# A change to a kernel

A Trainium2 kernel in raw Bass. Each change is traced through the code before it is run; then its result is given, and at the end why.

## The inputs

From the reference program:

~~~python
kernel_name = 'mk_adaln_ffn_d4_seqx_r8_621cd3'
~~~

The reference program's inputs, by name, type and shape:

~~~text
x: float32 [4, 256, 256]
fside_BxSxS_0: float32 [4, 256, 256]
cond_512: float32 [4, 64]
L0_cond_w: float32 [256]
L0_cond_u: float32 [256]
L0_ffn_gate_weight: float32 [128, 256]
L0_ffn_gate_up_proj: float32 [48, 192, 256]
L0_ffn_down_proj: float32 [48, 256, 96]
L0_ffn_old_to_new: int32 [128]
L1_cond_w: float32 [256]
L1_cond_u: float32 [256]
L1_ffn_router_w: float32 [8, 256]
L1_ffn_wg: float32 [8, 256, 176]
L1_ffn_wu: float32 [8, 256, 176]
L1_ffn_wd: float32 [8, 176, 256]
L1_ffn_sg: float32 [256, 352]
L1_ffn_su: float32 [256, 352]
L1_ffn_sd: float32 [352, 256]
L2_cond_w: float32 [256]
L2_cond_u: float32 [256]
L2_ffn_gate_w: float32 [14, 256]
L2_ffn_cls_w: float32 [14, 256]
L2_ffn_extra_scale: float32 [14]
L2_ffn_extra_bias: float32 [14]
L2_ffn_wg: float32 [14, 176, 256]
L2_ffn_wu: float32 [14, 176, 256]
L2_ffn_wd: float32 [14, 256, 176]
L2_ffn_sg: float32 [352, 256]
L2_ffn_su: float32 [352, 256]
L2_ffn_sd: float32 [256, 352]
L3_cond_w: float32 [256]
L3_cond_u: float32 [256]
L3_ffn_gate_weight: float32 [16, 256]
L3_ffn_fc_up_blocks_scale: float32 [16, 16, 128]
L3_ffn_fc_up_global_scale: float32 [1]
L3_ffn_fc_down_blocks_scale: float32 [16, 8, 256]
L3_ffn_fc_down_global_scale: float32 [1]
L3_ffn_fc_up_qweights: int32 [16, 256, 128]
L3_ffn_fc_down_qweights: int32 [16, 128, 256]
~~~

## The kernel

This version passes the check below. Parts that the changes do not touch are left out, as marked.

~~~python
from contextlib import ExitStack
import concourse.bass as bass
from concourse import mybir
P = 128
NB, NT, C = 4, 256, 256
TOK = NB * NT
KT = C // P
HALF = TOK // 2
TT = TOK // P
TH = TT // 2
NL = 4
TD = 64
UNITS = KT * NB
HB = 4
E0, KEPT, CAP, I0 = 128, 48, 96, 96
E1, I1, SH1 = 8, 176, 352
E2, I2, SH2 = 14, 176, 352
E3, I3, GROUP = 16, 128, 16
EPS = 1e-20
CH0 = KEPT * I0 // P
CH = [CH0, -(-(E1 * I1 + SH1) // P), (E2 * I2 + SH2) // P, E3]
EG, AG, BG = 4, 32, 3
assert EG * AG == P and AG * BG == CAP and EG * I0 == BG * P
NGR = KEPT // EG
NCH = NGR * BG
NV = 5
MARK = -3e38
XG = 6
WKV_IN = [(UNITS, NGR), (UNITS + NGR, 5), (UNITS + NGR + 5, 7), (0, 0)]
assert sum(n for _, n in WKV_IN) == (NL - 1) * UNITS
HEAD = [0, 4, 4, 4]
C0 = [0] + [sum(CH[1:l]) for l in range(1, NL)]
S0 = [2 * c for c in C0]
GLU = C0[3]
KG = [0, 2 * (E1 + 1), 2 * (E2 + 1), 2 * E3]
UPC = 2 * KT * P
DN0 = UPC + P
WC = DN0 + C
GW = [E0, E1, 2 * E2, E3]
G0 = [sum(GW[:l]) for l in range(NL)]
NG = P // GROUP
QLOADS = 2 + KT + 1
# ... lines 43 to 45 left out
ALU = mybir.AluOpType
ACT = mybir.ActivationFunctionType
AX = mybir.AxisListType.X
def wait(eng, sem, value):
    if not isinstance(value, int) or value > 0:
        eng.wait_ge(sem, value)
def place(layer, k):
    if k < 4 or (k >= 2 * CH[layer] - 4 and layer < NL - 1):
        return k // 4 * 2 + k % 2, k % 4 // 2
    return k // 2, k % 2
FIRSTS = (0, 2)
def steps(eng, layer, body, behind=None, more=0):
    s0, c0, n, head = S0[layer], C0[layer], 2 * CH[layer], HEAD[layer] + more
    for k in range(head):
# ... lines 60 to 73 left out
def build(nc, xT, fT, cond, wu, o2n_row, o2n_col, gwT, rconst, gscale, wglu, wq, s_up, s_down, sel3,
          ident, tri, iota, out):
    with ExitStack() as ctx:
        def sb(name, shape, dt=F32):
            return ctx.enter_context(nc.sbuf_tensor(name, shape, dt))
        def sem(name):
            return ctx.enter_context(nc.semaphore(name))
        x = sb("x", [P, KT, TOK])
        cnd = sb("cnd", [P, KT, TOK])
        R = sb("R", [P, NL * UNITS, NT])
        fs = sb("fs", [P, UNITS, NT])
        ek = sb("ek", [P, UNITS, NT])
        ekv = sb("ekv", [P, UNITS, NT])
        fwd = sb("fwd", [P, 2, 2, NT])
        bwd = sb("bwd", [P, 2, 2, NT])
        dif = sb("dif", [P, 2, 2, NT])
# ... lines 90 to 100 left out
        gws = sb("gws", [P, KT, sum(GW)])
        v8 = sb("v8", [P, TT, 8])
        r8 = sb("r8", [P, 4, TT])
        rcs = sb("rcs", [P, 2, E2])
        gsc = sb("gsc", [P, 2])
        ident_s = sb("ident_s", [P, P])
        with ExitStack() as layer0:
            def sb0(name, shape, dt=F32):
                return layer0.enter_context(nc.sbuf_tensor(name, shape, dt))
            wup = sb0("wup", [P, 2, 2 * KT, BG * P])
            wdn = sb0("wdn", [I0, 2, EG, C])
            xg = sb0("xg", [P, XG, C])
            xT_g = sb0("xT_g", [P, 2, KT, EG, CAP])
# ... lines 114 to 116 left out
            L = sb0("L", [P, NCH, NV])
# ... lines 118 to 121 left out
            with ExitStack() as routing:
                def sbr(name, shape, dt=F32):
                    return routing.enter_context(nc.sbuf_tensor(name, shape, dt))
# ... lines 125 to 147 left out
                V = sbr("V", [P, 2, NV, TH, KEPT], BF16)
                B = sbr("B", [P, 2, BG, NV, TH, KEPT], BF16)
                A = sbr("A", [P, TH, KEPT, AG], BF16)
                M = sbr("M", [P, NCH * NV, EG])
# ... lines 152 to 169 left out
        ctab = nc.dram_tensor("ctab", (TOK, C), F32, kind="Internal").ap()
        y_ps = ctx.enter_context(nc.psum_tensor("y_ps", [P, KT, 2, HALF], F32))
        g_ps = ctx.enter_context(nc.psum_tensor("g_ps", [P, 2, HALF], F32))
        u_ps = ctx.enter_context(nc.psum_tensor("u_ps", [P, HALF], F32))
        r_ps = ctx.enter_context(nc.psum_tensor("r_ps", [P, 512], F32))
        in_x, in_te, in_wu = sem("in_x"), sem("in_te"), sem("in_wu")
        in_fs = [sem("in_fs0"), sem("in_fs1")]
# ... lines 177 to 184 left out
        w_deq_part, sum_ready = sem("w_deq_part"), sem("sum_ready")
# ... lines 186 to 195 left out
        ek_ready = sem("ek_ready")
        uk_ready, uk_more, euk_ready, wexp_ready = (sem("uk_ready"), sem("uk_more"), sem("euk_ready"),
                                                    sem("wexp_ready"))
        dif_ready, scan_ready, num_ready, R_ready = (sem("dif_ready"), sem("scan_ready"),
                                                     sem("num_ready"), sem("R_ready"))
        tables_ready, iota_ready = sem("tables_ready"), sem("iota_ready")
        gwt_done, gwn_ready, gwp_done, gwp_ready, miss_ready = (
            sem("gwt_done"), sem("gwn_ready"), sem("gwp_done"), sem("gwp_ready"), sem("miss_ready"))
        logits0_done, shifted, exp0_ready, chosen0, pos_done = (
            sem("logits0_done"), sem("shifted"), sem("exp0_ready"), sem("chosen0"), sem("pos_done"))
        V_ready, AB_ready, lists_done = sem("V_ready"), sem("AB_ready"), sem("lists_done")
        idx_ready, gate0_ready = sem("idx_ready"), sem("gate0_ready")
        ctok_turned, ctok_ready, ctab_in = sem("ctok_turned"), sem("ctok_ready"), sem("ctab_in")
# ... lines 209 to 216 left out
        BLOCKS = [(hf, m) for hf in range(2) for m in range(KT)]
        def blk(tensor, hf, m):
            return tensor[:, m, hf * HALF:(hf + 1) * HALF]
        def of_half(hf):
            return slice(hf * TT // 2, (hf + 1) * TT // 2)
        def batches(tensor, hf):
            return tensor[:, 0:UNITS, :].rearrange("p (k b) n -> p k (b n)", k=KT
                                                   )[:, :, hf * HALF:(hf + 1) * HALF]
        def half_units(hf, kt):
            return slice(kt * NB + hf * NB // 2, kt * NB + (hf + 1) * NB // 2)
        UNIT0 = [kt * NB + hf * NB // 2 + b for hf in range(2) for kt in range(KT) for b in range(NB // 2)]
        def unit(tensor, q):
            return tensor[:, bass.ds(q, 1), :].rearrange("p a n -> p (a n)")
        def unit_back(tensor, q):
            return unit(tensor, q)[:, ::-1]
        @block.sync
        def _(sp):
            def load_up(u, c, slot):
                wait(sp, up_lo_ready, u - 1)
                sp.dma_start(raw[:, slot, 0:DN0], wglu[bass.ds(c + CH0, 1), :, 0:DN0].rearrange("a p n -> p (a n)")
                             ).then_inc(raw_up_in[slot], 16)
            def load_down(u, c, slot):
                wait(sp, down_lo_ready, u - 1)
                sp.dma_start(raw[:, slot, DN0:WC],
                             wglu[bass.ds(c + CH0, 1), :, DN0:WC].rearrange("a p n -> p (a n)")
                             ).then_inc(raw_down_in[slot], 16)
            def load_pair(u):
                load_up(u + 1, u + 1, 1)
                load_down(u, u, 0)
                load_up(u + 2, u + 2, 0)
                load_down(u + 1, u + 1, 1)
            def load_group(g):
                s = g % 2
                wait(sp, u0_done, 2 * (g - 1))
                for j in range(BG):
                    sp.dma_start(wup[:, s, :, j * P:(j + 1) * P],
                                 wglu[g * BG + j, :, 0:UPC].rearrange("p (q n) -> p q n", n=P)
                                 ).then_inc(wup_in[s], 16)
                wait(sp, d0_done, BG * (g - 1))
                sp.dma_start(wdn[:, s, :, :],
                             wglu[g * BG:(g + 1) * BG, :, DN0:WC].rearrange("a p n -> (a p) n")
                             .rearrange("(e i) n -> i e n", i=I0)).then_inc(wdn_in[s], 16)
            sp.dma_start(batches(fs, 0), fT.rearrange("k p n -> p k n")[:, :, 0:HALF]).then_inc(in_fs[0], 16)
            sp.dma_start(te[:, :, :].rearrange("p b n -> p (b n)"), cond.to_broadcast([P, NB * TD])
                         ).then_inc(in_te, 16)
            sp.dma_start(wus[:, :, :, :].rearrange("p a b c -> p (a b c)"), wu).then_inc(in_wu, 16)
            sp.dma_start(batches(fs, 1), fT.rearrange("k p n -> p k n")[:, :, HALF:TOK]
                         ).then_inc(in_fs[1], 16)
            sp.dma_start(x[:, :, :], xT.rearrange("k p n -> p k n")).then_inc(in_x, 16)
            for dst, src in ((o2n_ci[:, :], o2n_col),
                             (rcs[:, :, :].rearrange("p a n -> p (a n)"),
                              rconst.to_broadcast([P, 2 * E2])),
                             (gsc[:, :], gscale.to_broadcast([P, 2])),
                             (ident_s[:, :], ident), (tri_s[:, :], tri), (iota_s[:, :], iota)):
                sp.dma_start(dst, src).then_inc(in_rc, 16)
            sp.dma_start(gws[:, :, :], gwT).then_inc(in_gw, 16)
            load_group(0)
            load_group(1)
            load_up(0, 0, 0)
            load_up(1, 1, 1)
            load_down(0, 0, 0)
            load_down(1, 1, 1)
            for hf in range(2):
                sp.wait_ge(ctok_ready, 2 * hf + 2)
                sp.dma_start(ctab.rearrange("(i p) c -> p i c", p=P)[:, of_half(hf), :], ctok[:, of_half(hf), :]
                             ).then_inc(ctab_in, 16)
# ... lines 283 to 305 left out
            with sp.Fori(1, E3 // 2) as i:
                for slot in range(2):
                    sp.wait_ge(up_hi_ready, i * 2 + (GLU + slot - 1))
                    load_q(i * 2 + slot, slot)
            for n, (hf, m) in enumerate(BLOCKS):
                sp.wait_ge(x_ready, (NL - 1) * len(BLOCKS) + n + 1)
                sp.dma_start(out[m, :, hf * HALF:(hf + 1) * HALF], blk(x, hf, m)).then_inc(out_done, 16)
            sp.wait_ge(out_done, 16 * len(BLOCKS))
        @block.tensor
        def _(pe):
            def split_mm(dst, w_at, rhs_hi, rhs_lo, start, stop):
                n = 0
                for slot, cols, k in w_at:
                    for w, r in ((w_hi, rhs_hi), (w_hi, rhs_lo), (w_lo, rhs_hi)):
                        n += 1
                        mm = pe.matmul(dst, w[:, slot, cols], r(k), start=start and n == 1,
                                       stop=stop and n == 3 * len(w_at), skip_group_check=True)
                return mm
            def up(layer, gs, c, k):
# ... lines 325 to 327 left out
                def col(j):
                    return slice(j * P, (j + 1) * P)
                def hi(kt):
                    return c_hi[:, kt, tok]
                def lo(kt):
                    return c_lo[:, kt, tok]
# ... lines 334 to 337 left out
                if layer < 3:
                    wait(pe, h_ready, gs - 1)
                elif k < 2:
                    pe.wait_ge(h_ready, S0[3])
                else:
                    pe.wait_ge(act_ready, gs - 1)
                split_mm(g_ps[:, par, :], [(slot, col(j), j) for j in range(KT)], hi, lo,
                         True, True).then_inc(g_ready, 1)
                if layer < 3:
                    wait(pe, t_ready, gs)
                    split_mm(u_ps[:, :], [(slot, col(KT + j), j) for j in range(KT)], hi, lo,
                             True, True).then_inc(u_ready, 1)
            def gate(layer, gs, c, k):
                off, hf = place(layer, k)
                par, slot = k % 2, off % 2
                tok = slice(hf * HALF, (hf + 1) * HALF)
                if k in FIRSTS:
                    pe.wait_ge(gates_ready, 2 * (layer - 1) + hf + 1)
                wait(pe, act_ready, gs + 1)
                if layer == 3:
                    wait(pe, h_ready, gs)
                pe.matmul(g_ps[:, par, :] if layer < 3 else u_ps[:, :],
                          w_hi[0:KG[layer], slot, UPC:DN0], gates[0:KG[layer], tok],
                          start=True, stop=True, skip_group_check=True).then_inc(gate_ready, 1)
            def down(layer, gs, c, k):
                off, hf = place(layer, k)
                slot, start = off % 2, k in FIRSTS
                if hf == 0:
                    pe.wait_ge(down_lo_ready, c + 1)
                def product(m, w, r, first=False):
                    return pe.matmul(y_ps[:, m, hf, :], w[:, slot, DN0 + m * P:DN0 + (m + 1) * P],
                                     r[:, k % HB, :], start=start and first, stop=False,
                                     skip_group_check=True)
# ... lines 371 to 378 left out
            def logits(layer, hf):
                pe.wait_ge(c_ready, 4 * layer + 2 * hf + 2)
                n = GW[layer]
                for i in range(TT)[of_half(hf)]:
                    for kt in range(KT):
                        mm = pe.matmul(y_ps[:, 0, 0, i * n:(i + 1) * n], cnd[:, kt, i * P:(i + 1) * P],
                                       gws[:, kt, G0[layer]:G0[layer] + n],
                                       start=kt == 0, stop=kt == KT - 1, skip_group_check=True)
                if hf == 1:
                    mm.then_inc(logits_ready, 1)
            def renumber_gate():
                pe.wait_ge(in_gw, 16)
                for kt in range(KT):
                    mm = pe.transpose(r_ps[:, kt * P:(kt + 1) * P], gws[:, kt, 0:E0], ident_s[:, :])
                mm.then_inc(gwt_done, 1)
                pe.wait_ge(tables_ready, 1)
                pe.matmul(u_ps[:, KT * KEPT:(KT + 1) * KEPT], ones16[:, :], remap16[:, :],
                          start=True, stop=True, skip_group_check=True)
                pe.wait_ge(gwn_ready, 1)
                for kt in range(KT):
                    mm = pe.matmul(u_ps[:, kt * KEPT:(kt + 1) * KEPT], gwn[:, kt * P:(kt + 1) * P], remap[:, :],
                                   start=True, stop=True, skip_group_check=True)
                mm.then_inc(gwp_done, 1)
            def logits0(hf):
                pe.wait_ge(c_ready, 2 * hf + 2)
                pe.wait_ge(gwp_ready, 1)
                for i in range(TT)[of_half(hf)]:
                    o = i % TH * KEPT
                    for kt in range(KT):
                        mm = pe.matmul(y_ps[:, 0, hf, o:o + KEPT], cnd[:, kt, i * P:(i + 1) * P],
                                       gwp[:, kt, :], start=kt == 0, stop=kt == KT - 1,
                                       skip_group_check=True)
                mm.then_inc(logits0_done, 1)
            def turn_c(hf):
                wait(pe, ctok_ready, 2 * hf)
                for n in range(TH // 2):
                    for j in range(2):
                        i = hf * TH + 2 * n + j
                        for kt in range(KT):
                            mm = pe.transpose(g_ps[:, n, j * C + kt * P:j * C + (kt + 1) * P],
                                              cnd[:, kt, i * P:(i + 1) * P], ident_s[:, :])
                    mm.then_inc(ctok_turned, 1)
            def positions(hf):
                pe.wait_ge(chosen0, hf + 1)
                for i in range(TT)[of_half(hf)]:
                    for j in range(i + 1):
                        o = i % TH * KEPT
                        mm = pe.matmul(y_ps[:, 1, hf, o:o + KEPT], (tri16 if j == i else ones16)[:, :],
                                       sel16[:, j, :], start=j == 0, stop=j == i, skip_group_check=True)
                mm.then_inc(pos_done, 1)
            def lists(hf):
                pe.wait_ge(AB_ready, hf + 1)
                n = BG * NV * EG
                for i in range(TT)[of_half(hf)]:
                    for g in range(NGR):
                        bank, o = (u_ps, r_ps)[g // (NGR // 2)], g % (NGR // 2) * n
                        mm = pe.matmul(bank[:, o:o + n].rearrange("p (k e) -> p k e", e=EG),
                                       A[:, i % TH, g * EG:(g + 1) * EG, :].rearrange("p e a -> p (e a)"),
                                       B[:, hf, :, :, i % TH, g * EG:(g + 1) * EG]
                                       .rearrange("p k v e -> p (k v) e"),
                                       start=i == 0 and g % (NGR // 2) == 0, stop=i == TT - 1,
                                       skip_group_check=True)
                mm.then_inc(lists_done, 1)
            def turn_x(g, b):
                j = g * BG + b
                pe.wait_ge(xg_in[j % XG], 16 * (j // XG + 1))
                wait(pe, xT_ready, j)
                for kt in range(KT):
                    mm = pe.transpose(r_ps[:, kt * P:(kt + 1) * P], xg[:, j % XG, kt * P:(kt + 1) * P],
                                      ident_s[:, :])
                mm.then_inc(xg_turned, 1)
            def up0(g, pair):
                s = g % 2
                if pair == 0:
                    pe.wait_ge(xT_ready, (g + 1) * BG)
                    pe.wait_ge(wup_in[s], 16 * BG * (g // 2 + 1))
                wait(pe, hT_ready, 2 * g + pair)
                bank = u_ps[0:I0, 0:4 * CAP].rearrange("p (e q n) -> p e q n", e=2, q=2)
                for e in range(2):
# ... lines 458 to 464 left out
            def down0(g):
# ... lines 466 to 468 left out
                for b in range(BG):
                    if b == 0:
                        wait(pe, o_lo_ready, BG * g - 1)
                    if b == 2:
                        wait(pe, o_lo_ready, BG * g)
                    for e in range(EG):
                        mm = pe.matmul(g_ps[e * AG:(e + 1) * AG, b // 2, b % 2 * C:(b % 2 + 1) * C],
# ... lines 476 to 478 left out
            def combine(g, b, hf):
                if hf == 0:
                    pe.wait_ge(o_lo_ready, g * BG + b + 1)
                    pe.wait_ge(P1_ready, g * BG + b + 1)
                first, last = g == b == 0, g == NGR - 1 and b == BG - 1
                for m in range(KT):
                    for n, o in enumerate((o_hi, o_lo)):
                        mm = pe.matmul(y_ps[:, m, hf, :], o[:, b, m * P:(m + 1) * P],
                                       P1[:, b, hf * HALF:(hf + 1) * HALF], start=first and n == 0,
                                       stop=last and n == 1, skip_group_check=True)
                return mm
            def combined(g, b):
                for hf in range(2):
                    mm = combine(g, b, hf)
                mm.then_inc(comb_done, 1)
            def turn(layer):
                pe.wait_ge(gcat_ready, layer)
                kg = KG[layer]
                for hf, bank in enumerate((r_ps[0:kg, :], y_ps[0:kg, 0, 1, :])):
                    for i in range(TT // 2):
                        mm = pe.transpose(bank[:, i * P:(i + 1) * P],
                                          gcat[:, hf * (TT // 2) + i, 0:kg].bitcast(F32), ident_s[:, :])
                    mm.then_inc(turned, 1)
            pe.wait_ge(in_rc, 6 * 16)
            renumber_gate()
            for hf in range(2):
                logits0(hf)
                turn_c(hf)
                positions(hf)
                lists(hf)
            for b in range(BG):
                turn_x(0, b)
            for g in range(NGR):
                for b in range(BG):
                    if g + 1 < NGR:
                        turn_x(g + 1, b)
# ... lines 515 to 556 left out
        def _(act):
            def up_hi(c, slot, glu):
                if glu:
                    act.wait_ge(raw_up_in[slot], (c - slot) * 8 + 16)
                    act.activation(w_hi[:, slot, 0:DN0], raw[:, slot, 0:DN0], ACT.Copy
                                   ).then_inc(up_hi_ready, 1)
                else:
                    act.wait_ge(w_deq, c - GLU + 1)
                    act.activation(w_hi[:, slot, 0:C], raw[:, slot, 0:C], ACT.Copy)
                    act.activation(w_hi[0:KG[3], slot, UPC:DN0], raw_sel[:, slot, :], ACT.Copy
                                   ).then_inc(up_hi_ready, 1)
            def first_up_hi(layer):
                for slot in range(2):
                    up_hi(C0[layer] + slot, slot, layer < 3)
            def down_hi(slot, c, glu):
                if glu:
                    act.wait_ge(raw_down_in[slot], (c - slot) * 8 + 16)
                act.activation(w_hi[:, slot, DN0:WC], raw[:, slot, DN0:WC], ACT.Copy
                               ).then_inc(down_hi_ready, 1)
            def sigmoid_x(layer, hf):
                for m in range(KT):
                    if layer:
                        act.wait_ge(x_ready, 4 * (layer - 1) + 2 * hf + m + 1)
                    elif hf == m == 0:
                        act.wait_ge(in_x, 16)
                    act.activation(blk(cnd, hf, m), blk(x, hf, m), ACT.Sigmoid).then_inc(sig_ready, 1)
            def split_c(layer, hf):
                for m in range(KT):
                    act.wait_ge(c_ready, 4 * layer + 2 * hf + m + 1)
                    act.activation(blk(c_hi, hf, m), blk(cnd, hf, m), ACT.Copy).then_inc(c_hi_ready, 1)
            def route_exp(hf):
                act.wait_ge(shifted, hf + 1)
                act.activation(ex0[:, of_half(hf), :], lg0[:, of_half(hf), :], ACT.Exp).then_inc(exp0_ready, 1)
            def route_rows(hf):
                act.wait_ge(chosen0, hf + 1)
                act.activation(V[:, hf, 0, :, :], sel16[:, of_half(hf), :], ACT.Copy, scale=row1[:, 0:1])
                for i in range(TH):
                    ins = act.activation(V[:, hf, 1, i, :], sel16[:, hf * TH + i, :], ACT.Copy,
                                         scale=float(P * (hf * TH + i)))
                ins.then_inc(V_ready, 1)
            def store_c(hf):
                for n in range(TH // 2):
                    act.wait_ge(ctok_turned, 2 * hf + n + 1)
                    i = hf * TH + 2 * n
                    act.activation(ctok[:, i:i + 2, :].rearrange("p i c -> p (i c)"), g_ps[:, n, :], ACT.Copy
                                   ).then_inc(ctok_ready, 1)
            def router_act(layer):
                n = GW[layer]
                if layer == 2:
                    act.wait_ge(logits_ready, layer)
                    scores = y_ps[:, 0, 0, 0:TT * n].rearrange("p (i e) -> p i e", i=TT)
                    act.activation(lg[:, :, E2:2 * E2], scores[:, :, E2:2 * E2], ACT.Silu
                                   ).then_inc(rexp, 1)
                    n = E2
                if layer == 3:
                    n = 2 * E3
                act.wait_ge(lgt, layer)
                act.activation(ex[:, :, 0:n], lg[:, :, 0:n], ACT.Exp).then_inc(rexp, 1)
            def gates_copy(layer, hf):
                act.wait_ge(turned, 2 * (layer - 1) + hf + 1)
                kg = KG[layer]
                bank = r_ps[0:kg, :] if hf == 0 else y_ps[0:kg, 0, 1, :]
                act.activation(gates[0:kg, hf * HALF:(hf + 1) * HALF], bank, ACT.Copy
                               ).then_inc(gates_ready, 1)
            def exp_uk(layer):
                act.wait_ge(uk_more, layer)
                e = R[:, layer * UNITS:(layer + 1) * UNITS, :]
                act.activation(e, e, ACT.Exp).then_inc(euk_ready, 1)
            def move_x(g, b):
                j = g * BG + b
                act.wait_ge(xg_turned, j + 1)
                if b == 0:
                    wait(act, u0_done, 2 * (g - 1))
                act.activation(xT_g[:, g % 2, :, :, b * AG:(b + 1) * AG],
                               r_ps[:, 0:KT * P].rearrange("p (k e a) -> p k e a", k=KT, e=EG), ACT.Copy
                               ).then_inc(xT_ready, 1)
            def silu0(g, pair):
                act.wait_ge(u0_done, 2 * g + pair + 1)
                wait(act, hT_ready, 2 * g + pair - 1)
                bank = u_ps[0:I0, 0:4 * CAP].rearrange("p (e q n) -> p e q n", e=2, q=2)
                act.activation(a0[:, pair, :, :], bank[:, :, 0, :], ACT.Silu).then_inc(a0_ready, 1)
            def out_hi(g, b):
                j = g * BG + b
                act.wait_ge(d0_done, j + 2 if b == 0 else j + 1)
                wait(act, comb_done, j - BG + 1)
                act.activation(o_hi[:, b, :], g_ps[:, b // 2, b % 2 * C:(b % 2 + 1) * C], ACT.Copy,
                               scale=gate0[:, j:j + 1]).then_inc(o_hi_ready, 1)
# ... lines 644 to 682 left out
            for layer in range(1, NL):
                def silu(gs, k):
                    par = k % 2
                    act.wait_ge(g_ready, gs + 1)
                    wait(act, t_ready, gs - 1)
                    act.activation(act_g[:, par, :], g_ps[:, par, :], ACT.Silu if layer < 3 else ACT.Relu
                                   ).then_inc(act_ready, 1)
                silu(S0[layer], 0)
                router_act(layer)
                def body(gs, c, k):
# ... lines 693 to 701 left out
                    if k == 1 or k == 2:
                        if k == 1:
                            wait(act, y_done, S0[layer])
                        down_hi(k - 1, C0[layer] + k - 1, layer < 3)
                        if k == 2 and layer == 3:
# ... lines 707 to 725 left out
                    act.wait_ge(h_ready, gs + 1)
                    wait(act, y_done, gs - 3)
                    act.activation(h_hi[:, k % HB, :], h[:, k % 2, :], ACT.Copy).then_inc(h_hi_ready, 1)
                    if k == n - 1 and layer < NL - 1:
# ... lines 730 to 737 left out
        def _(dve):
            count = [0]
            def link(ins):
                count[0] += 1
                ins.then_inc(dve_done, 1)
                dve.wait_ge(dve_done, count[0])
            def scans(q, src_q, buf):
                dec = decay[:, bass.ds(q, 1)].to_broadcast([P, NT])
                for n, src in enumerate((ekv, ek)):
                    dve.tensor_tensor_scan(fwd[:, buf, n, :], dec, unit(src, src_q), 0.0, ALU.mult, ALU.add)
                    last = dve.tensor_tensor_scan(bwd[:, buf, n, ::-1], dec, unit_back(src, src_q), 0.0,
                                                  ALU.mult, ALU.add)
                last.then_inc(scan_ready, 1)
            def invert(o, buf):
                dve.wait_ge(num_ready, o + 1)
                den = fwd[:, buf, 1, :]
                dve.tensor_scalar(den, den, 1e-8, None, ALU.max).then_inc(R_ready, 1)
                dve.wait_ge(R_ready, o * 3 + 1)
                dve.reciprocal(den, den).then_inc(R_ready, 1)
            def ratio(o, q, buf):
                dve.wait_ge(R_ready, o * 3 + 2)
                dve.scalar_tensor_tensor(out=unit(R, q), in0=fwd[:, buf, 0, :],
                                         scalar=oscale[:, bass.ds(q, 1)], in1=fwd[:, buf, 1, :],
                                         op0=ALU.mult, op1=ALU.mult).then_inc(R_ready, 1)
                dve.wait_ge(R_ready, o * 3 + 3)
            dve.wait_ge(in_te, 16)
            dve.tensor_reduce(tfs[:, :], te[:, :, :], AX, ALU.add).then_inc(tf_ready, 1)
            dve.wait_ge(in_fs[0], 16)
            dve.tensor_scalar(batches(ek, 0), batches(fs, 0), 30.0, None, ALU.min).then_inc(kmin_ready, 1)
            dve.wait_ge(in_wu, 16)
            def add_u0(hf):
                for kt in range(KT):
                    units = half_units(hf, kt)
                    ins = dve.tensor_scalar(R[:, units, :], fs[:, units, :], wus[:, 0, 1, kt:kt + 1], 30.0,
                                            ALU.add, ALU.min)
                ins.then_inc(uk_ready, 1)
            def weigh(hf):
                dve.wait_ge(ek_ready, hf + 1)
                link(dve.tensor_tensor(batches(ekv, hf), batches(ek, hf), batches(fs, hf), ALU.mult))
# ... lines 777 to 788 left out
                                   tf[:, :].unsqueeze(1).to_broadcast(shape), 0.2, 0.8,
                                   ALU.mult, ALU.add))
            weigh(0)
            def scans0(o):
                scans(UNIT0[o], UNIT0[o], o % 2)
            def finish0(o):
                invert(o, o % 2)
                ratio(o, UNIT0[o], o % 2)
            def router0_tables():
                dve.wait_ge(in_rc, 6 * 16)
                dve.tensor_copy(tri16[:, :], tri_s[:, :])
                dve.memset(ones16[:, :], 1.0)
                dve.tensor_tensor(row[:, :], ident_s[:, :], iota_s[:, :], ALU.mult)
                dve.tensor_reduce(mask4[:, :], ident_s[:, :].rearrange("p (e a) -> p e a", e=EG), AX, ALU.add)
                link(dve.tensor_copy(o2n_c[:, :], o2n_ci[:, :]))
                dve.tensor_reduce(row1[:, :], row[:, :], AX, ALU.add)
                link(dve.tensor_scalar(remap[:, :], iota_s[:, 0:KEPT], o2n_c[:, 0:1], None, ALU.is_equal))
                dve.tensor_copy(remap16[:, :], remap[:, :]).then_inc(tables_ready, 1)
                link(dve.tensor_scalar(row1[:, :], row1[:, :], 1.0, None, ALU.add))
            def missing():
                dve.wait_ge(gwp_ready, 1)
                link(dve.tensor_scalar(miss[:, :], u_ps[:, KT * KEPT:(KT + 1) * KEPT], 1.0, None, ALU.min))
                link(dve.tensor_scalar(miss[:, :], miss[:, :], -1.0, 1e30, ALU.add, ALU.mult))
            scans0(0)
            for o in range(UNITS // 2 - 1):
                scans0(o + 1)
                if o == 0:
                    dve.wait_ge(in_fs[1], 16)
                    dve.tensor_scalar(batches(ek, 1), batches(fs, 1), 30.0, None, ALU.min
                                      ).then_inc(kmin_ready, 1)
                    add_u0(1)
                if o == 1:
                    router0_tables()
                finish0(o)
            finish0(UNITS // 2 - 1)
            def cond(layer, hf):
                for m in range(KT):
                    dve.wait_ge(sig_ready, 4 * layer + 2 * hf + m + 1)
                    q = layer * UNITS + m * NB + hf * NB // 2
                    dve.tensor_tensor(blk(cnd, hf, m), blk(cnd, hf, m),
                                      R[:, q:q + NB // 2, :].rearrange("p a n -> p (a n)"), ALU.mult
                                      ).then_inc(c_ready, 1)
            def spread(v, n):
                return v.unsqueeze(2).to_broadcast([P, TT, n])
            def add_y(layer, hf):
                if layer == 0:
                    dve.wait_ge(y0_done, hf + 1)
                else:
                    last = max(k for k in range(2 * CH[layer]) if place(layer, k)[1] == hf)
                    dve.wait_ge(y_done, S0[layer] + last + 1)
                for m in range(KT):
                    dve.tensor_tensor(blk(x, hf, m), blk(x, hf, m), y_ps[:, m, hf, :], ALU.add
                                      ).then_inc(x_ready, 1)
            def product(layer, gs, k):
                par = k % 2
                dve.wait_ge(act_ready, gs + 1)
                if layer < 3:
                    dve.wait_ge(u_ready, gs + 1)
                other = u_ps[:, :] if layer < 3 else act_g[:, par, :]
                dve.tensor_tensor(t[:, par, :], act_g[:, par, :], other, ALU.mult).then_inc(t_ready, 1)
            def softmax_parts(layer, src, n):
                link(dve.tensor_reduce(r8[:, 0, :], src, AX, ALU.max))
                dve.tensor_tensor(lg[:, :, 0:n], src, spread(r8[:, 0, :], n), ALU.subtract
                                  ).then_inc(lgt, 1)
                dve.wait_ge(rexp, [0, 1, 3, 4][layer])
                ins = dve.tensor_reduce(r8[:, 1, :], ex[:, :, 0:n], AX, ALU.add)
                if layer == 2:
                    link(ins)
            def top2(src, n, low):
                for i in range(TT):
                    ins = dve.max(v8[:, i, :], src[:, i, 0:n])
                link(ins)
                link(dve.memset(v8[:, :, 2:8], 2 * low))
                for i in range(TT):
                    ins = dve.match_replace(top[:, i, 0:n], v8[:, i, :], src[:, i, 0:n], low)
                link(ins)
            def chosen(dst, src, n, low):
                link(dve.scalar_tensor_tensor(out=dst, in0=top[:, :, 0:n], scalar=low,
                                              in1=src, op0=ALU.is_equal, op1=ALU.mult))
            def parts(g, n, one):
                n += one
                link(dve.tensor_copy(gcat[:, :, 0:n], g[:, :, 0:n]))
                dve.tensor_tensor(gcat[:, :, n:2 * n], g[:, :, 0:n], gcat[:, :, 0:n].bitcast(F32),
                                  ALU.subtract).then_inc(gcat_ready, 1)
            def magnitude(dst, src):
                return dve.scalar_tensor_tensor(out=dst, in0=src, scalar=-1.0, in1=src, op0=ALU.mult,
                                                op1=ALU.max)
            def route_choose(hf):
# ... lines 877 to 885 left out
                link(ins)
                dve.tensor_scalar(sel16[:, half, :], mk0[:, half, :], MARK, None, ALU.is_equal).then_inc(chosen0, 1)
                dve.tensor_tensor(lg0[:, half, :], lg0[:, half, :],
                                  v8[:, half, 0:1].to_broadcast([P, TH, KEPT]), ALU.subtract).then_inc(shifted, 1)
# ... lines 890 to 942 left out
            def place_tokens(g, b):
                j = g * BG + b
                wait(dve, comb_done, j - BG + 1)
                dve.tensor_scalar(P1[:, b, :], iota_tok[:, :], tokf[:, j:j + 1], None, ALU.is_equal
                                  ).then_inc(P1_ready, 1)
            def hidden0(g, pair):
                dve.wait_ge(a0_ready, 2 * g + pair + 1)
                wait(dve, d0_done, BG * (g - 1))
                bank = u_ps[0:I0, 0:4 * CAP].rearrange("p (e q n) -> p e q n", e=2, q=2)
                dve.tensor_tensor(hT[:, g % 2, 2 * pair:2 * pair + 2, :], a0[:, pair, :, :], bank[:, :, 1, :],
                                  ALU.mult).then_inc(hT_ready, 1)
            def out_lo(g, b):
                j = g * BG + b
                dve.wait_ge(o_hi_ready, j + 2 if b == 0 else j + 1)
                dve.scalar_tensor_tensor(out=o_lo[:, b, :], in0=g_ps[:, b // 2, b % 2 * C:(b % 2 + 1) * C],
                                         scalar=gate0[:, j:j + 1], in1=o_hi[:, b, :].bitcast(F32),
                                         op0=ALU.mult, op1=ALU.subtract).then_inc(o_lo_ready, 1)
# ... lines 960 to 1004 left out
            def dequantize(e, slot):
                dve.wait_ge(q_in[slot], (e - slot) * (8 * QLOADS) + 16 * QLOADS)
                dve.wait_ge(down_lo_ready, e + (GLU - 1))
                up, dn = raw[:, slot, 0:C], raw[:, slot, DN0:WC]
                dve.scalar_tensor_tensor(out=up, in0=raw_q[:, slot, 0:C], scalar=-8.0,
                                         in1=raw_s[:, slot, 0:C], op0=ALU.add, op1=ALU.mult)
                dve.scalar_tensor_tensor(out=dn, in0=raw_q[:, slot, C:2 * C], scalar=-8.0,
                                         in1=raw_s[:, slot, C:2 * C], op0=ALU.add, op1=ALU.mult
                                         ).then_inc(w_deq_part, 1)
                dve.wait_ge(w_deq_part, e * 2 + 1)
                dve.tensor_scalar(up, up, gsc[:, 0:1], None, ALU.mult).then_inc(w_deq_part, 1)
                dve.tensor_scalar(dn, dn, gsc[:, 1:2], None, ALU.mult).then_inc(w_deq, 1)
            def weights_lo(slot, cols, hi_sem, lo_sem, c):
                dve.wait_ge(hi_sem, c + 1)
                dve.tensor_tensor(w_lo[:, slot, cols], raw[:, slot, cols],
                                  w_hi[:, slot, cols].bitcast(F32), ALU.subtract).then_inc(lo_sem, 1)
            def wkv(q, k):
                if k == 0:
                    scans(q, q % UNITS, 0)
                if k == 2:
                    invert(q, 0)
                if k == 3:
                    ratio(q, q, 0)
            def up_lo(c, slot, glu):
                weights_lo(slot, slice(0, UPC if glu else C), up_hi_ready, up_lo_ready, c)
            def down_lo(c, slot):
                weights_lo(slot, slice(DN0, WC), down_hi_ready, down_lo_ready, c)
            def first_up_lo(layer):
                for slot in range(2):
                    up_lo(C0[layer] + slot, slot, layer < 3)
# ... lines 1035 to 1070 left out
            for layer in range(1, NL):
                product(layer, S0[layer], 0)
                router(layer)
                def body(gs, c, k):
# ... lines 1075 to 1085 left out
                    dve.wait_ge(gate_ready, gs + 1)
                    wait(dve, h_lo_ready, gs - 1)
                    gate_ps = g_ps[:, par, :] if layer < 3 else u_ps[:, :]
                    dve.tensor_tensor(h[:, par, :], t[:, par, :], gate_ps, ALU.mult).then_inc(h_ready, 1)
# ... lines 1090 to 1121 left out
        def _(pool):
            def lo_part(dst, src, hi):
                return pool.tensor_tensor(dst, src, hi.bitcast(F32), ALU.subtract)
            def wkv_dif(o, q, src_q, buf):
                e, dv, d = unit(R, q), dif[:, buf, 0, :], dif[:, buf, 1, :]
                pool.tensor_tensor(d, e, unit(ek, src_q), ALU.subtract).then_inc(dif_ready, 1)
                pool.wait_ge(dif_ready, o * 2 + 1)
                pool.tensor_tensor(dv, d, unit(fs, src_q), ALU.mult).then_inc(dif_ready, 1)
            def wkv_sum(o, buf):
                pool.wait_ge(scan_ready, o + 1)
                pool.wait_ge(dif_ready, o * 2 + 2)
                s = fwd[:, buf, :, :].rearrange("p f n -> p (f n)")
                pool.tensor_tensor(s, s, bwd[:, buf, :, :].rearrange("p f n -> p (f n)"), ALU.add
                                   ).then_inc(sum_ready, 1)
                pool.wait_ge(sum_ready, o + 1)
                pool.tensor_tensor(s, s, dif[:, buf, :, :].rearrange("p f n -> p (f n)"), ALU.add
                                   ).then_inc(num_ready, 1)
            def dif0(o):
                if o == UNITS // 2:
                    pool.wait_ge(euk_ready, 2)
                if o >= 2:
                    pool.wait_ge(num_ready, o - 1)
                wkv_dif(o, UNIT0[o], UNIT0[o], o % 2)
            def sum0(o):
                wkv_sum(o, o % 2)
            def wkv(q, k):
                if k == 0:
                    wkv_dif(q, q, q % UNITS, 0)
                if k == 1:
                    wkv_sum(q, 0)
            def split_c(layer, hf):
                for m in range(KT):
                    pool.wait_ge(c_hi_ready, 4 * (layer - 1) + 2 * hf + m + 1)
                    lo_part(blk(c_lo, hf, m), blk(cnd, hf, m), blk(c_hi, hf, m)).then_inc(c_lo_ready, 1)
            def tables():
                pool.wait_ge(in_rc, 6 * 16)
                pool.tensor_copy(iota_a[:, :], iota_s[:, 0:AG]).then_inc(iota_ready, 1)
                for i in range(TT):
                    ins = pool.tensor_scalar(iota_tok[:, i * P:(i + 1) * P], iota_s[:, :], float(i * P), None, ALU.add)
                ins.then_inc(iota_ready, 1)
            def add_u(layer):
                for kt in range(KT):
                    q = layer * UNITS + kt * NB
                    ins = pool.tensor_scalar(R[:, q:q + NB, :], fs[:, kt * NB:(kt + 1) * NB, :],
                                             wus[:, layer, 1, kt:kt + 1], 30.0, ALU.add, ALU.min)
                ins.then_inc(uk_more, 1)
            def gather(g, b):
                j = g * BG + b
                wait(pool, xg_turned, j - XG + 1)
                pool.indirect_dma_start(out=xg[:, j % XG, :], out_offset=None, in_=ctab,
                                        in_offset=bass.IndirectOffsetOnAxis(ap=idx[:, j:j + 1], axis=0)
                                        ).then_inc(xg_in[j % XG], 16)
            pool.wait_ge(euk_ready, 1)
            dif0(0)
            dif0(1)
            for o in range(UNITS):
                sum0(o)
                if o < UNITS - 2:
                    dif0(o + 2)
                if o == 1:
                    tables()
            for layer in range(1, NL):
                add_u(layer)
            pool.wait_ge(idx_ready, 1)
            pool.wait_ge(ctab_in, 32)
            for g in range(2):
                for b in range(BG):
                    gather(g, b)
            for g in range(NGR):
                q = UNITS + g
                if q % UNITS == 0:
                    pool.wait_ge(euk_ready, 2 + q // UNITS)
                pool.wait_ge(num_ready, q)
                wkv_dif(q, q, q % UNITS, 0)
                for b in range(BG):
                    if g + 2 < NGR:
                        gather(g + 2, b)
                    if b == 1:
                        wkv_sum(q, 0)
            pool.wait_ge(euk_ready, 1 + NL)
            for layer in range(1, NL):
                split_c(layer, 0)
                split_c(layer, 1)
                def body(gs, c, k):
                    pool.wait_ge(h_hi_ready, gs + 1)
                    lo_part(h_lo[:, k % HB, :], h[:, k % 2, :], h_hi[:, k % HB, :]).then_inc(h_lo_ready, 1)
                steps(pool, layer, body, wkv)
def constants():
# ... lines 1210 to 1223 left out
    iota = np.tile(np.arange(E0, dtype=np.float32), (P, 1))
    return sels, sel3, np.eye(P, dtype=np.float32), tri, iota
def pack_glu(gate, up, down, sel, chunks):
    import numpy as np
    pad = chunks * P - gate.shape[1]
    gate, up = (np.pad(a, ((0, 0), (0, pad))) for a in (gate, up))
    down = np.pad(down, ((0, pad), (0, 0)))
    gu = [a.reshape(KT, P, chunks, P).transpose(2, 1, 0, 3).reshape(chunks, P, KT * P) for a in (gate, up)]
    return np.concatenate(gu + [sel, down.reshape(chunks, P, C)], axis=2)
def kernel(**inputs):
# ... lines 1234 to 1239 left out
    def rows(w):
        return w.reshape(-1, C).T
    def cols(w):
        return w.transpose(0, 2, 1).reshape(-1, C)
# ... lines 1244 to 1275 left out
    aps = [nc.dram_tensor(k, v.shape, _mybir.dt.from_np(v.dtype), kind="ExternalInput").ap()
           for k, v in arrays.items()]
    out = nc.dram_tensor("out", (KT, P, TOK), F32, kind="ExternalOutput").ap()
# ... lines 1279 to 1282 left out
~~~

## The check

Each version is built for the chip and then run in the instruction-level simulator with its race detector on. The run must end, and the outputs must be finite and agree with the reference within bounds. A version can fail by a data race, a semaphore race, a deadlock, NaN or inf, wrong values, a read of memory that it has not written, or a refusal by the build. The simulator fills memory that was never written with NaN and refuses most reads of bytes that still belong to an earlier tile.

## Change 1, to the kernel above

~~~diff
--- before.py
+++ after.py
@@ -104,6 +104,7 @@
         rcs = sb("rcs", [P, 2, E2])
         gsc = sb("gsc", [P, 2])
         ident_s = sb("ident_s", [P, P])
+        minus_s = sb("minus_s", [P, P])
         with ExitStack() as layer0:
             def sb0(name, shape, dt=F32):
                 return layer0.enter_context(nc.sbuf_tensor(name, shape, dt))
@@ -199,6 +200,7 @@
         dif_ready, scan_ready, num_ready, R_ready = (sem("dif_ready"), sem("scan_ready"),
                                                      sem("num_ready"), sem("R_ready"))
         tables_ready, iota_ready = sem("tables_ready"), sem("iota_ready")
+        minus_ready, eukv_ready = sem("minus_ready"), sem("eukv_ready")
         gwt_done, gwn_ready, gwp_done, gwp_ready, miss_ready = (
             sem("gwt_done"), sem("gwn_ready"), sem("gwp_done"), sem("gwp_ready"), sem("miss_ready"))
         logits0_done, shifted, exp0_ready, chosen0, pos_done = (
@@ -260,15 +262,15 @@
             sp.dma_start(te[:, :, :].rearrange("p b n -> p (b n)"), cond.to_broadcast([P, NB * TD])
                          ).then_inc(in_te, 16)
             sp.dma_start(wus[:, :, :, :].rearrange("p a b c -> p (a b c)"), wu).then_inc(in_wu, 16)
-            sp.dma_start(batches(fs, 1), fT.rearrange("k p n -> p k n")[:, :, HALF:TOK]
-                         ).then_inc(in_fs[1], 16)
-            sp.dma_start(x[:, :, :], xT.rearrange("k p n -> p k n")).then_inc(in_x, 16)
             for dst, src in ((o2n_ci[:, :], o2n_col),
                              (rcs[:, :, :].rearrange("p a n -> p (a n)"),
                               rconst.to_broadcast([P, 2 * E2])),
                              (gsc[:, :], gscale.to_broadcast([P, 2])),
                              (ident_s[:, :], ident), (tri_s[:, :], tri), (iota_s[:, :], iota)):
                 sp.dma_start(dst, src).then_inc(in_rc, 16)
+            sp.dma_start(batches(fs, 1), fT.rearrange("k p n -> p k n")[:, :, HALF:TOK]
+                         ).then_inc(in_fs[1], 16)
+            sp.dma_start(x[:, :, :], xT.rearrange("k p n -> p k n")).then_inc(in_x, 16)
             sp.dma_start(gws[:, :, :], gwT).then_inc(in_gw, 16)
             load_group(0)
             load_group(1)
@@ -399,6 +401,22 @@
                     mm = pe.matmul(u_ps[:, kt * KEPT:(kt + 1) * KEPT], gwn[:, kt * P:(kt + 1) * P], remap[:, :],
                                    start=True, stop=True, skip_group_check=True)
                 mm.then_inc(gwp_done, 1)
+            def wkv_sums(o):
+                q, buf = UNIT0[o], o % 2
+                bank = y_ps[:, buf, 1, :]
+                num, den = bank[:, 0:NT], bank[:, NT:2 * NT]
+                def add(dst, diagonal, src, start, stop):
+                    return pe.matmul(dst, diagonal[:, :], src, start=start, stop=stop, skip_group_check=True)
+                wait(pe, R_ready, 3 * (o - 1))
+                pe.wait_ge(eukv_ready, o + 1)
+                add(num, ident_s, dif[:, buf, 0, :], True, False)
+                add(den, ident_s, unit(R, q), False, False)
+                pe.wait_ge(scan_ready, o + 1)
+                add(num, minus_s, unit(ekv, q), False, False)
+                add(den, minus_s, unit(ek, q), False, False)
+                add(bank, ident_s, fwd[:, buf, :, :].rearrange("p f n -> p (f n)"), False, False)
+                add(bank, ident_s, bwd[:, buf, :, :].rearrange("p f n -> p (f n)"), False, True
+                    ).then_inc(num_ready, 1)
             def logits0(hf):
                 pe.wait_ge(c_ready, 2 * hf + 2)
                 pe.wait_ge(gwp_ready, 1)
@@ -500,12 +518,24 @@
                                           gcat[:, hf * (TT // 2) + i, 0:kg].bitcast(F32), ident_s[:, :])
                     mm.then_inc(turned, 1)
             pe.wait_ge(in_rc, 6 * 16)
+            pe.wait_ge(minus_ready, 1)
+            wkv_sums(0)
+            wkv_sums(1)
             renumber_gate()
-            for hf in range(2):
-                logits0(hf)
-                turn_c(hf)
-                positions(hf)
-                lists(hf)
+            wkv_sums(2)
+            wkv_sums(3)
+            logits0(0)
+            turn_c(0)
+            wkv_sums(4)
+            positions(0)
+            wkv_sums(5)
+            wkv_sums(6)
+            lists(0)
+            wkv_sums(7)
+            logits0(1)
+            turn_c(1)
+            positions(1)
+            lists(1)
             for b in range(BG):
                 turn_x(0, b)
             for g in range(NGR):
@@ -748,15 +778,16 @@
                     last = dve.tensor_tensor_scan(bwd[:, buf, n, ::-1], dec, unit_back(src, src_q), 0.0,
                                                   ALU.mult, ALU.add)
                 last.then_inc(scan_ready, 1)
-            def invert(o, buf):
+            def invert(o, buf, sums=None):
                 dve.wait_ge(num_ready, o + 1)
                 den = fwd[:, buf, 1, :]
-                dve.tensor_scalar(den, den, 1e-8, None, ALU.max).then_inc(R_ready, 1)
+                dve.tensor_scalar(den, den if sums is None else sums[:, NT:2 * NT], 1e-8, None, ALU.max
+                                  ).then_inc(R_ready, 1)
                 dve.wait_ge(R_ready, o * 3 + 1)
                 dve.reciprocal(den, den).then_inc(R_ready, 1)
-            def ratio(o, q, buf):
+            def ratio(o, q, buf, sums=None):
                 dve.wait_ge(R_ready, o * 3 + 2)
-                dve.scalar_tensor_tensor(out=unit(R, q), in0=fwd[:, buf, 0, :],
+                dve.scalar_tensor_tensor(out=unit(R, q), in0=fwd[:, buf, 0, :] if sums is None else sums[:, 0:NT],
                                          scalar=oscale[:, bass.ds(q, 1)], in1=fwd[:, buf, 1, :],
                                          op0=ALU.mult, op1=ALU.mult).then_inc(R_ready, 1)
                 dve.wait_ge(R_ready, o * 3 + 3)
@@ -792,10 +823,12 @@
             def scans0(o):
                 scans(UNIT0[o], UNIT0[o], o % 2)
             def finish0(o):
-                invert(o, o % 2)
-                ratio(o, UNIT0[o], o % 2)
+                sums = y_ps[:, o % 2, 1, :]
+                invert(o, o % 2, sums)
+                ratio(o, UNIT0[o], o % 2, sums)
             def router0_tables():
                 dve.wait_ge(in_rc, 6 * 16)
+                dve.tensor_scalar(minus_s[:, :], ident_s[:, :], -1.0, None, ALU.mult).then_inc(minus_ready, 1)
                 dve.tensor_copy(tri16[:, :], tri_s[:, :])
                 dve.memset(ones16[:, :], 1.0)
                 dve.tensor_tensor(row[:, :], ident_s[:, :], iota_s[:, :], ALU.mult)
@@ -811,14 +844,14 @@
                 link(dve.tensor_scalar(miss[:, :], miss[:, :], -1.0, 1e30, ALU.add, ALU.mult))
             scans0(0)
             for o in range(UNITS // 2 - 1):
+                if o == 0:
+                    router0_tables()
                 scans0(o + 1)
                 if o == 0:
                     dve.wait_ge(in_fs[1], 16)
                     dve.tensor_scalar(batches(ek, 1), batches(fs, 1), 30.0, None, ALU.min
                                       ).then_inc(kmin_ready, 1)
                     add_u0(1)
-                if o == 1:
-                    router0_tables()
                 finish0(o)
             finish0(UNITS // 2 - 1)
             def cond(layer, hf):
@@ -1125,25 +1158,23 @@
             def wkv_dif(o, q, src_q, buf):
                 e, dv, d = unit(R, q), dif[:, buf, 0, :], dif[:, buf, 1, :]
                 pool.tensor_tensor(d, e, unit(ek, src_q), ALU.subtract).then_inc(dif_ready, 1)
-                pool.wait_ge(dif_ready, o * 2 + 1)
+                pool.wait_ge(dif_ready, (o - UNITS) * 2 + 1)
                 pool.tensor_tensor(dv, d, unit(fs, src_q), ALU.mult).then_inc(dif_ready, 1)
             def wkv_sum(o, buf):
                 pool.wait_ge(scan_ready, o + 1)
-                pool.wait_ge(dif_ready, o * 2 + 2)
+                pool.wait_ge(dif_ready, (o - UNITS) * 2 + 2)
                 s = fwd[:, buf, :, :].rearrange("p f n -> p (f n)")
                 pool.tensor_tensor(s, s, bwd[:, buf, :, :].rearrange("p f n -> p (f n)"), ALU.add
                                    ).then_inc(sum_ready, 1)
-                pool.wait_ge(sum_ready, o + 1)
+                pool.wait_ge(sum_ready, o - UNITS + 1)
                 pool.tensor_tensor(s, s, dif[:, buf, :, :].rearrange("p f n -> p (f n)"), ALU.add
                                    ).then_inc(num_ready, 1)
-            def dif0(o):
+            def euk_v(o):
                 if o == UNITS // 2:
                     pool.wait_ge(euk_ready, 2)
-                if o >= 2:
-                    pool.wait_ge(num_ready, o - 1)
-                wkv_dif(o, UNIT0[o], UNIT0[o], o % 2)
-            def sum0(o):
-                wkv_sum(o, o % 2)
+                wait(pool, num_ready, o - 1)
+                pool.tensor_tensor(dif[:, o % 2, 0, :], unit(R, UNIT0[o]), unit(fs, UNIT0[o]), ALU.mult
+                                   ).then_inc(eukv_ready, 1)
             def wkv(q, k):
                 if k == 0:
                     wkv_dif(q, q, q % UNITS, 0)
@@ -1172,16 +1203,14 @@
                                         in_offset=bass.IndirectOffsetOnAxis(ap=idx[:, j:j + 1], axis=0)
                                         ).then_inc(xg_in[j % XG], 16)
             pool.wait_ge(euk_ready, 1)
-            dif0(0)
-            dif0(1)
             for o in range(UNITS):
-                sum0(o)
-                if o < UNITS - 2:
-                    dif0(o + 2)
+                euk_v(o)
                 if o == 1:
                     tables()
-            for layer in range(1, NL):
-                add_u(layer)
+                if o == 3:
+                    pool.wait_ge(in_fs[1], 16)
+                if o in (3, 5, 7):
+                    add_u(o // 2)
             pool.wait_ge(idx_ready, 1)
             pool.wait_ge(ctab_in, 32)
             for g in range(2):
~~~

### Trace

1. Hunks in order, facts only.
- SBUF gains `minus_s`, [P, P] F32, 512 bytes per partition. Semaphores `minus_ready` and `eukv_ready` are new.
- Sync queue: the six `in_rc` loads move ahead of `in_fs[1]` and `in_x`.
- PE: new `wkv_sums(o)` writes `y_ps[:, o % 2, 1, :]`, reads `dif`, `R`, `ekv`, `ek`, `fwd`, `bwd`, and increments `num_ready`. The eight calls are interleaved with `renumber_gate`, `logits0`, `turn_c`, `positions` and `lists`.
- DVE: `invert` and `ratio` take `sums` in PSUM. `router0_tables` writes `minus_s` and moves to o == 0.
- Pool: `dif0` and `sum0` go; `euk_v` writes `dif[:, o % 2, 0, :]`. In the `dif_ready` and `sum_ready` counts, o becomes o - UNITS. `add_u(1..3)` moves to o = 3, 5, 7 behind an `in_fs[1]` wait.

2. Arithmetic. The old result was fwd + bwd + (e − ek)·v over fwd + bwd + (e − ek). The new numerator is `dif` = e·v, minus `ekv` = ek·v, plus fwd, plus bwd. The new denominator is e − ek + fwd + bwd. They are algebraically equal. The operands are F32 without a float32r view, and each identity product contributes one element and zeros. `ek` and e are exponentials of values clamped at 30, so no inf enters for zero to multiply. The values close.

3. Written bits. Does the den matmul, with start False, add stale data? HALF = 512, so `bank` is exactly one 2 KiB bank. The first matmul has start on columns 0:256; the Trainium skill's PSUM page says this clears bits for the whole bank in the written quadrants. Columns 256:512 therefore have clear bits, and `add(den, ident_s, unit(R, q), False, False)` overwrites. The next four matmuls add, since both column ranges are now set. The groups in that bank do not interleave with another start. The moving width is at most 512 and the output is F32, both legal.

4. PSUM reuse. Units o = 0, 2, 4, 6 use y_ps (0,1), and odd ones use (1,1). For o = 0 and 1, `wait(pe, R_ready, 3 * (o - 1))` gives −3 and 0, which are skipped. For o = 2 it is 3, which is all of finish0(0), including the ratio read. For o = 5 it is 12, and for o = 7 it is 18, all of finish0(5). DVE thus never reads the bank being rewritten. `logits0(0)` uses (0,0) and `positions(0)` uses (1,0), different banks. `logits0(1)` writes (0,1) after `c_ready` 4. Those cond products need the second-half R, which finish0(4) to finish0(7) produce, each ending on `R_ready` 3o+3. `positions(1)` on (1,1) comes after `chosen0` 2, and its bank follows the same PE order. Closed for the printed functions.

5. DVE operands. `tensor_scalar` reads `sums[:, NT:2*NT]` from PSUM and writes `fwd[:, buf, 1, :]`. `scalar_tensor_tensor` has in0 in PSUM and in1 in SBUF: one PSUM tensor input, legal. The write to `fwd` den follows `wait_ge(num_ready, o + 1)`, incremented by the last of the matmuls, which complete in program order, so PE has finished reading `fwd`. Scans of o+2 into the same buffer follow finish0(o).

6. `dif` and `R`. Pool `euk_v(2)` waits `num_ready` 1, so PE has read buffer 0 of unit 0. `euk_v(7)` waits 6, so unit 5 is done. PE waits `eukv_ready` o+1 before `dif` and `R`. Pool itself waited `euk_ready` 1, or 2 at o = 4, so the exponentials of R are behind that. The ratio write to R follows `num_ready` o+1, which follows both readers. UNIT0 is 0, 1, 4, 5, 2, 3, 6, 7: first-half units only for o < 4, so the `in_fs[1]` wait at o == 3 precedes unit 2 of `fs`.

7. `ek` and `ekv` on PE. They are read after `scan_ready` o+1, whose scans read the same units on DVE after `weigh` and `ek_ready`. `weigh` ends in `link`, so it has completed. Where `weigh(1)` stands is in left-out lines, but the scans of those units already consume it.

8. `minus_s`. Written in `router0_tables` after `in_rc` 96, carrying `minus_ready`; PE waits 1. `ident_s` is covered by `in_rc` on PE. Bytes are written before the first read.

9. Shared `num_ready`. PE gives counts 1 to 8, Pool gives 9 onward. Can a Pool increment stand in for a PE one? Pool executes `pool.wait_ge(num_ready, q)` with q = 8 before its first `wkv_sum(8)`, so no. `dif_ready`: for o = 8 the waits are 1 and 2; for o = 9, 3 and 4. They match, since `euk_v` no longer increments it. `sum_ready`: o = 8 waits 1, also matching. The first `wkv_dif(8)` overwrites `dif` buffer 0 after count 8, so PE has read it.

10. Early `add_u`. It needs `fs` both halves, the second waited at o == 3, and `wus`, which DVE waited for (`in_wu`) before `uk_ready`, ahead of the first exponentials. It writes R from unit 8 on, disjoint from units 0 to 7. Could `exp_uk(1)` raise `euk_ready` to 2 before the second-half exponentials? In the old order Pool needed `euk_ready` 2 at dif0(4) before any `uk_more`, so ACT must do the second half first; that holds still.

11. Progress at the start. DVE: scans0(0), tables (needs `in_rc`, issued with no waits before it), scans0(1), add_u0(1), finish0(0). PE sums(0) needs scan 1, `eukv_ready` 1 and `minus_ready`; sums(1) needs scan 2. Neither needs `renumber_gate`. finish0(0) needs only sums(0). sums(2) needs `R_ready` 3 and scan 3; DVE reaches scans0(2) after finish0(0). sums(3) needs 6 and scan 4, given by scans0(3) after finish0(1). finish0(3) then allows cond and `logits0(0)`. `tables()` on Pool waits only for `in_rc`. ACT's place for the `gwn` copy is left out; it now depends on sums(0) and sums(1), which need only the first-half exponentials.

12. Progress in the second half. PE order is logits0(0), turn_c(0), sums 4, positions(0), sums 5, 6, lists(0), sums 7. A cycle would arise if DVE ran scans0(4) only after needing `pos_done` 1, finish0(5) before `chosen0` 1, or finish0(7) before `AB_ready` 1. The DVE sequence stands in left-out lines 1035 to 1070, so this cannot be closed. The printed lines show no cycle.

13. Space. Growth is 512 bytes and the total cannot be formed from the printed lines.

14. Weighing. No certain fault was met. The riskiest new access is PE rewriting a y_ps bank that DVE reads, closed by `wait(pe, R_ready, 3 * (o - 1))`. The residue is a deadlock through the left-out DVE order, then the space. The forecast is a pass.

Verdict before the run: it passes the check (chance of passing: 77 in 100).

### Result

The version passed the check. It also gave the right result on a Trainium2 chip.

## Why change 1 passed

A near version failed with a data race:

~~~text
RaceCondition: Single-core race (core 0)
READ(fs) without proper synchronization with prior op WRITE(fs) that updates in_fs1 to 16, but this READ only waited on in_fs1 >= 0. The prior op is SDMA packets on HWDGE queue of SP (qSPDynamicHW) engines 0,1,2,3,4,5,6,7,8,9,10,11,12,13,14,15 (#9 on engine 0).
Prior Instruction I-61 :  SP DMACopy out=[dt.float32@fs_set+512:[[2048, 128], [1024, 2], [1, 512]]] in=[dt.float32@in_fT_set+512:[[1024, 128], [131072, 2], [1, 512]]] queue=qSPDynamicHW mode=Copy oob_is_err=True cce_op=AluOpType.bypass single_packet=False ant_dge_precooked=True  update:S[in_fs1]+=16
[cut]
~~~

From that version to this one:

~~~diff
--- before.py
+++ after.py
@@ -1208,4 +1208,6 @@
                 if o == 1:
                     tables()
+                if o == 3:
+                    pool.wait_ge(in_fs[1], 16)
                 if o in (3, 5, 7):
                     add_u(o // 2)
~~~

The easiest place to break is the early `add_u`. In the kernel before the change it ran after all eight trips of the Pool loop, hence after `pool.wait_ge(euk_ready, 2)` at `o == UNITS // 2`, which stands behind the second-half work. The change calls `add_u(o // 2)` first at o = 3, one trip before that wait. Its slices `fs[:, kt * NB:(kt + 1) * NB, :]` cover units 0 to 7, while the DMA counted by `in_fs[1]` fills units 2, 3, 6 and 7. `UNIT0` keeps `euk_v(0)` to `euk_v(3)` on units 0, 1, 4 and 5, so nothing earlier on Pool orders those bytes.

`pool.wait_ge(in_fs[1], 16)` at o == 3 closes it. The near version lacks only that wait. Its message has a READ(fs) that "only waited on in_fs1 >= 0" against the DMA I-61, whose destination `fs_set+512` is exactly the second half. The message does not name the reader; it is likely the first instruction of `add_u(1)`.

The deciding rule is the message's: a read must be ordered behind the DMA that writes its bytes. The Trainium skill's DMA page agrees that only the full count of 16 means all data landed.

The new sums hold too: the clear by the first matmul covers the whole bank, and `wait(pe, R_ready, 3 * (o - 1))` keeps PE behind the ratio reads.

The trace in hindsight. Step 10 decided it, with step 6: `add_u` needs both halves of `fs`, and the wait at o == 3 supplies the second. Step 6's unit order 0, 1, 4, 5, 2, 3, 6, 7 recounts correctly, as do steps 4 and 9. Step 12 left open whether the left-out DVE order closes a cycle with `positions(0)`, sums 5 and sums 7; the run ended, so it does not. Step 13's open space total is settled by the build. Step 7 rested partly on the unseen place of `weigh(1)`, and steps 10 and 11 on the unseen ACT order. Step 14 named the bank reuse as the riskiest access, while the near run shows that the early `fs` read was at least as exposed.

To carry over. When a block is moved earlier on its engine, list the waits it used to stand behind and compare them with every byte it reads, here both halves of `fs` against a wait that comes one trip later.
